# A change to a kernel

A Trainium2 kernel in raw Bass. Each change is traced through the code before it is run; then its result is given, and at the end why.

## The inputs

From the reference program:

~~~python
kernel_name = 'mk_vit_tower_d4_tok_img1024_r4_b042b9'
~~~

The reference program's inputs, by name, type and shape:

~~~text
x: float32 [16, 3, 112, 112]
L0_tok_W1: float32 [768, 256]
L0_tok_b1: float32 [256]
L0_tok_W2: float32 [256, 256]
L0_tok_b2: float32 [256]
L0_attn_Wq: float32 [512, 256]
L0_attn_Wkv_down: float32 [64, 256]
L0_attn_Wk_up: float32 [512, 64]
L0_attn_Wv_up: float32 [512, 64]
L0_attn_Wo: float32 [256, 512]
L0_ffn_Wg: float32 [256, 8]
L0_ffn_Ws1: float32 [256, 512]
L0_ffn_Ws3: float32 [256, 512]
L0_ffn_Ws2: float32 [512, 256]
L0_ffn_We1: float32 [8, 256, 512]
L0_ffn_We3: float32 [8, 256, 512]
L0_ffn_We2: float32 [8, 512, 256]
L1_attn_W1_q: float32 [64, 256]
L1_attn_W2_q: float32 [64, 256]
L1_attn_W1_k: float32 [64, 256]
L1_attn_W2_k: float32 [64, 256]
L1_attn_W_v: float32 [256, 256]
L1_attn_b_v: float32 [256]
L1_attn_W_out: float32 [256, 256]
L1_attn_b_out: float32 [256]
L1_ffn_w1: float32 [1024, 256]
L1_ffn_b1: float32 [1024]
L1_ffn_w2: float32 [256, 1024]
L1_ffn_b2: float32 [256]
L2_attn_Wq: float32 [256, 256]
L2_attn_bq: float32 [256]
L2_attn_Wk: float32 [256, 256]
L2_attn_bk: float32 [256]
L2_attn_Wv: float32 [256, 256]
L2_attn_bv: float32 [256]
L2_attn_Wo: float32 [256, 256]
L2_attn_bo: float32 [256]
L2_attn_conv_w: float32 [16, 16, 3]
L2_attn_conv_b: float32 [16]
L2_ffn_q_proj_w: float32 [128, 256]
L2_ffn_router_w: float32 [48, 128]
L2_ffn_aux_keys: float32 [1024, 128]
L2_ffn_aux_values: float32 [1024, 256]
L2_ffn_reliability_mask: float32 [1024]
L2_ffn_unc_w1: float32 [64, 256]
L2_ffn_unc_b1: float32 [64]
L2_ffn_unc_w2: float32 [1, 64]
L2_ffn_unc_b2: float32 [1]
L2_ffn_gate_w1: float32 []
L2_ffn_gate_bias: float32 []
L3_attn_Wq: float32 [256, 256]
L3_attn_Wk: float32 [256, 256]
L3_attn_Wv: float32 [256, 256]
L3_attn_Wo: float32 [256, 256]
L3_ffn_W_r: float32 [256, 256]
L3_ffn_W_k: float32 [256, 256]
L3_ffn_W_v: float32 [256, 256]
L3_ffn_mu_r: float32 [256]
L3_ffn_mu_k: float32 [256]
~~~

## The kernel

This version passes the check below. Parts that the changes do not touch are left out, as marked.

~~~python
from contextlib import ExitStack
from itertools import zip_longest
import numpy as np
import concourse.bass as bass
from concourse import mybir
ALU = mybir.AluOpType
ACT = mybir.ActivationFunctionType
AX = mybir.AxisListType
F32 = mybir.dt.float32
F16 = mybir.dt.float16
F8 = mybir.dt.float8e4
FR = mybir.dt.float32r
U32 = mybir.dt.uint32
P = 128
IMAGES = 16
TOK = 49
SLOT = 64
PAIR = 2
TILES = IMAGES // PAIR
LANES = 2
STEPS = TILES // LANES
VALID = PAIR * TOK
D = 256
DC = D // P
PATCH = 768
PC = PATCH // P
HEADS = 16
HD = D // HEADS
HPC = P // HD
HPAIRS = HEADS // 2
VW = HD + 1
BIG_HEADS = 8
BIG_HD = 64
BIG_D = BIG_HEADS * BIG_HD
BIG_C = BIG_D // P
BIG_PAIRS = BIG_HEADS // 2
RANK = 64
FF = 512
FFC = FF // P
EXPERTS = 8
BRANCHES = EXPERTS + 1
HALF = IMAGES * TOK // 2
UNITS = FFC * 2
RING = 3
LINES = 6
LC = HEADS * LINES
QFF = 1024
QC = QFF // P
KWIN = 8
KOUT = 6
BLOCKS = 9
KPAD = KOUT * BLOCKS + 2
BLOCKS_A = 5
BOT = 128
RD = 48
RDP = 64
SLOTS = 1024
SC = SLOTS // P
UNC = 64
MASKED = -1e30
EPS = 1e-5
def done(i, lane):
    return i * LANES + (lane + 1)
def tile_of(i, lane):
    return i * LANES + lane
def spread(ap, axis, n):
    out = ap.unsqueeze(axis)
    shape = list(out.shape)
    shape[axis] = n
    return out.broadcast_to(shape)
class Shared:
    def __init__(self, sems, n):
        self.sems, self.base = sems, n * TILES
    def __getitem__(self, name):
        return self.sems[name]
    def done(self, i, lane):
        return i * LANES + (self.base + lane + 1)
class Own:
    def __init__(self, sem):
        self.sem, self.n = sem, 0
class Chain:
    def __init__(self, eng, own, per=0, steps=STEPS):
        self.eng, self.own, self.base, self.per, self.steps = eng, own, own.n, per, steps
        self.i, self.n = 0, own.n
    def enter(self, i):
        self.i, self.n = i, self.base
    def add(self, ins):
        self.n += 1
        ins.then_inc(self.own.sem, 1)
        return self.n
    def wait(self, n):
        self.eng.wait_ge(self.own.sem, self.i * self.per + n if self.per else n)
    def link(self, ins):
        self.wait(self.add(ins))
    def leave(self):
        if not self.per:
            self.own.n = self.n
        elif self.i is not None:
            assert self.n - self.base == self.per, (self.own.sem, self.n - self.base, self.per)
            self.own.n = self.base + self.per * self.steps
def lanes(i):
    return range(LANES) if i is not None else ()
def through(steps):
    for _ in steps:
        pass
def rounds(eng, steps, before):
    through(zip_longest(before, steps(0, None)))
    with eng.Fori(0, STEPS - 1) as i:
        through(steps(i + 1, i))
    return steps(None, STEPS - 1)
def build(nc, a, out, stages=99):
    with ExitStack() as ctx:
        def sb(name, shape, dt=F32):
            return ctx.enter_context(nc.sbuf_tensor(name, shape, dt))
        def sem(name):
            return ctx.enter_context(nc.semaphore(name))
        ps = ctx.enter_context(nc.psum_tensor("ps", [P, 8, 512], F32))
        def bank(lane, k):
            return ps[:, 4 * lane + k, :]
        def banks(lane, k, n):
            return ps[:, 4 * lane + k:4 * lane + k + n, :]
        class Carver:
            def __init__(self, base, size, dt=F32):
                self.base, self.size, self.dt, self.at = base, size, dt, 0
# ... lines 125 to 138 left out
        with nc.sbuf_tensor("experts_lo", [P, RING * expert_words], FR) as experts_lo:
            pass
        experts = sb("experts", [P, RING * expert_words])
        cut = Carver(experts, RING * expert_words)
        expert_up = [cut.take([P, 2, DC, FF]) for _ in range(RING)]
        expert_down = [cut.take([P, FFC, D]) for _ in range(RING)]
        cut = Carver(experts_lo, RING * expert_words, FR)
        up_lo = [cut.take([P, 2, DC, FF], FR) for _ in range(RING)]
        down_lo = [cut.take([P, FFC, D], FR) for _ in range(RING)]
        with nc.sbuf_tensor("up_hi", [P, 2, 2, DC, P], FR) as up_hi:
# ... lines 149 to 151 left out
        LATE = ("memory", "rope", "mix")
        loads = {}
        def load(group, name, view=None, shape=None, dt=F32):
            src = a[name] if view is None else view
            shape = shape or list(src.shape)
            t = late.take(shape, dt) if group in LATE else sb("w_" + name, shape, dt)
            loads.setdefault(group, []).append((t, src))
            return t
        def chunked(name):
            return a[name].rearrange("(c p) n -> p c n", p=P)
        def rows(name, n=P):
            return a[name].unsqueeze(0).broadcast_to([n, a[name].shape[0]])
# ... lines 164 to 224 left out
        def need(eng, group):
            eng.wait_ge(loaded[group], 16 * len(loads[group]))
# ... lines 227 to 250 left out
        with nc.sbuf_tensor("split", [P, split_words], FR) as split:
            pass
        arena = sb("arena", [P, arena_words])
        cut = Carver(padded, 5200)
# ... lines 255 to 265 left out
        def images(ap):
            r = len(ap.shape)
            names = " ".join(f"x{k}" for k in range(r - 1))
            v = ap.rearrange(f"{names} (b s) -> {names} b s", b=PAIR)
            return v[(slice(None),) * r + (slice(0, TOK),)]
        def compact(ap):
            r = len(ap.shape)
            names = " ".join(f"x{k}" for k in range(r - 1))
            return ap.rearrange(f"{names} (b s) -> {names} b s", b=PAIR)
        norm_sems = {k: sem("norm_" + k) for k in ("stats", "veps", "rstd", "xn", "xT_psum", "xT")}
        NORMS = ("big", "experts", "lines", "quant", "conv", "memory", "rope", "mix")
# ... lines 277 to 279 left out
        ATTENTIONS = ("lines", "conv", "rope")
        room_sems = {"room": sem("room")}
        ROOMS = ("big", "lines", "quant", "conv", "memory", "rope", "mix")
        early, late_part = Own(sem("dve_early")), Own(sem("dve_late"))
        own_pool = Own(sem("pool_own"))
        def all_read(dve, room, steps=STEPS):
            dve.wait_ge(room["room"], room.base + LANES * steps + LANES)
        def norm_stats(dve, s, chain, i, src=h, into=None):
            into = meanvar if into is None else into
            for l in range(LANES):
                n = chain.add(nc.vector.bn_stats(stat[:, l], src[:, tile_of(i, l)] if src is h else src[:, l]))
            chain.wait(n)
            nc.vector.memset(spare[:], 0.0)
            for l in range(LANES):
                nc.vector.bn_aggr(into[:, l], stat[:, l]).then_inc(s["stats"], 1)
        def norm_power(pool, s, i, lane):
            pool.wait_ge(s["stats"], s.done(i, lane))
            nc.gpsimd.tensor_tensor(rstd[:, lane, 0:1], meanvar[:, lane, 1:2], eps[:, 0:1],
                                    ALU.add).then_inc(s["veps"], 1)
            pool.wait_ge(s["veps"], s.done(i, lane))
            nc.gpsimd.tensor_tensor(rstd[:, lane, 1:2], rstd[:, lane, 0:1], half_power[:, 0:1],
                                    ALU.pow).then_inc(s["rstd"], 1)
        def norm_apply(dve, s, i, lane):
            dve.wait_ge(s["rstd"], s.done(i, lane))
            nc.vector.tensor_scalar(xn[:, lane], h[:, tile_of(i, lane)], meanvar[:, lane, 0:1],
                                    rstd[:, lane, 1:2], ALU.subtract, ALU.mult).then_inc(s["xn"], 1)
        def norm_turn(pe, s, i, lane):
            pe.wait_ge(s["xn"], s.done(i, lane))
            for c in range(DC):
                mm = pe.transpose(bank(lane, 0)[:, c * P:(c + 1) * P], xn[:, lane, c * P:(c + 1) * P],
                                  ident[:])
            mm.then_inc(s["xT_psum"], 1)
        def norm_keep(act, s, i, lane):
            act.wait_ge(s["xT_psum"], s.done(i, lane))
            nc.scalar.copy(xT[:, lane], bank(lane, 0)[:, 0:D].rearrange("p (c t) -> p c t", c=DC)
                           ).then_inc(s["xT"], 1)
        def norm_keep_twice(act, s, t, i, lane):
            act.wait_ge(s["xT_psum"], s.done(i, lane))
            src = bank(lane, 0)[:, 0:D].rearrange("p (b t) -> p b t", t=SLOT)[:, :, 0:TOK]
            nc.scalar.copy(xD[:, lane].rearrange("p c b j t -> p (c b) j t"), spread(src, 2, 2)
                           ).then_inc(t["xD"], 1)
        def values(pe, s, w, i, lane):
            for b in range(PAIR):
                for c in range(DC):
                    lhs = xD[:, lane, c, b].rearrange("p j t -> p (j t)")
                    mm = pe.matmul(bank(lane, 0)[0:VALID, b * D:(b + 1) * D], lhs, w[:, c],
                                   start=(c == 0), stop=(c == DC - 1))
            mm.then_inc(s["v_psum"], 1)
        def values_keep(act, s, i, before, lane):
            act.wait_ge(s["v_psum"], s.done(i, lane))
            if before is not None:
                act.wait_ge(s["o_psum"], s.done(before, lane))
            v = bank(lane, 0)[0:VALID].rearrange("p (b q j d) -> p b q j d", b=PAIR, j=2, d=HD)
            for j in range(2):
                last = nc.scalar.activation(vbd[:, lane, :, :, j, 0:HD], v[:, :, :, j], ACT.Copy,
                                            scale=vmask[:, j:j + 1])
            last.then_inc(s["v"], 1)
        def softmax_shift(dve, s, chain, sc, probs, i, lane):
            chain.link(nc.vector.tensor_reduce(smax[:, lane], sc, AX.X, ALU.max))
            nc.vector.tensor_tensor(probs, sc, spread(smax[:, lane], 2, TOK),
                                    ALU.subtract).then_inc(s["shifted"], 1)
        def softmax_exp(act, s, probs, scale, i, lane):
            act.wait_ge(s["shifted"], s.done(i, lane))
            nc.scalar.activation(probs, probs, ACT.Exp, scale=scale).then_inc(s["probs"], 1)
        def probs_turn(pe, s, probs, i, lane):
            pe.wait_ge(s["probs"], s.done(i, lane))
            flat = probs.rearrange("p h k -> p (h k)")
            for q in range(HPAIRS):
                mm = pe.transpose(bank(lane, 2 + q // 4)[0:VALID, (q % 4) * P:(q % 4 + 1) * P],
                                  flat[:, q * VALID:(q + 1) * VALID], ident[:])
            mm.then_inc(s["pT_psum"], 1)
        def probs_keep(act, s, pT, i, lane):
            act.wait_ge(s["pT_psum"], s.done(i, lane))
            nc.scalar.copy(pT[:, lane].rearrange("p (g q) t -> p g (q t)", g=2), banks(lane, 2, 2)[0:VALID]
                           ).then_inc(s["pT"], 1)
        def weigh(pe, s, pT, i, lane):
            pe.wait_ge(s["pT"], s.done(i, lane))
            pe.wait_ge(s["v"], s.done(i, lane))
            for b in range(PAIR):
                for q in range(HPAIRS):
                    mm = pe.matmul(bank(lane, 2)[SLOT * b:SLOT * (b + 1), q * 2 * VW:(q + 1) * 2 * VW],
                                   pT[:, lane, q, SLOT * b:SLOT * (b + 1)],
                                   vbd[:, lane, b, q].rearrange("p j d -> p (j d)"),
                                   start=True, stop=True)
            mm.then_inc(s["o_psum"], 1)
        def normalise(dve, s, chain, bias, i, lane):
            dve.wait_ge(s["o_psum"], s.done(i, lane))
            o = bank(lane, 2)[:, 0:HEADS * VW].rearrange("p (h d) -> p h d", h=HEADS)
            chain.link(nc.vector.reciprocal(rden[:, lane], o[:, :, HD]))
            dst = on[:, lane, 0:D].rearrange("p (h d) -> p h d", h=HEADS)
            ins = nc.vector.tensor_tensor(dst, o[:, :, 0:HD], spread(rden[:, lane], 2, HD), ALU.mult)
            if bias is not None:
                chain.link(ins)
                ins = nc.vector.tensor_tensor(on[:, lane, 0:D], on[:, lane, 0:D], bias[:], ALU.add)
            ins.then_inc(s["on"], 1)
        def heads_turn(pe, s, i, lane):
            pe.wait_ge(s["on"], s.done(i, lane))
            for c in range(DC):
                mm = pe.transpose(bank(lane, 3)[:, c * P:(c + 1) * P], on[:, lane, c * P:(c + 1) * P],
                                  ident[:])
            mm.then_inc(s["oT_psum"], 1)
        def heads_keep(act, s, i, lane):
            act.wait_ge(s["oT_psum"], s.done(i, lane))
            nc.scalar.copy(oT[:, lane, 0:DC], bank(lane, 3)[:, 0:D].rearrange("p (c t) -> p c t", c=DC)
                           ).then_inc(s["oT"], 1)
        def project_out(pe, s, w, i, lane):
            pe.wait_ge(s["oT"], s.done(i, lane))
            for c in range(DC):
                mm = pe.matmul(bank(lane, 2)[:, 0:D], oT[:, lane, c], w[:, c],
                               start=(c == 0), stop=(c == DC - 1))
            mm.then_inc(s["y_psum"], 1)
        def residual(dve, s, room, chain, bias, i, lane):
            dve.wait_ge(s["y_psum"], s.done(i, lane))
            n = tile_of(i, lane)
            src = bank(lane, 2)[:, 0:D]
            if bias is not None:
                chain.link(nc.vector.tensor_tensor(y[:, lane], src, bias[:], ALU.add))
                src = y[:, lane]
            nc.vector.tensor_tensor(h[:, n], h[:, n], src, ALU.add).then_inc(room["room"], 1)
        def load_group(sp, g):
            for t, src in loads[g]:
                sp.dma_start(t[:], src).then_inc(loaded[g], 16)
# ... lines 402 to 407 left out
            def sync(sp):
                sp.dma_start(patches[:, 0:2], a["patches"][:, 0:2]).then_inc(patches_in, 16)
                load_group(sp, "tokens")
                sp.dma_start(patches[:, 2:TILES], a["patches"][:, 2:TILES]).then_inc(patches_in, 16)
                for g in ("big", "gate", "lines", "quant", "conv"):
                    if g == "gate":
                        for j in range(RING):
                            sp.dma_start(expert_up[j][:], a["moe_up"][j]).then_inc(weights_in[j], 16)
                            sp.dma_start(expert_down[j][:], a["moe_down"][j]).then_inc(weights_in[j], 16)
                    load_group(sp, g)
# ... lines 418 to 437 left out
            def scalar(act, before):
                need(act, "tokens")
                act.wait_ge(zeroed, 4)
                with act.Fori(0, STEPS) as i:
                    for l in range(LANES):
                        act.wait_ge(u_psum, done(i, l))
                        for m in range(DC):
                            last = nc.scalar.activation(images(hid[:, l, m]),
                                                        compact(bank(l, 0)[:, m * VALID:(m + 1) * VALID]),
                                                        ACT.Silu, bias=b1t[:, m:m + 1])
                        last.then_inc(hid_ready, 1)
            def vector(dve, before):
                need(dve, "tokens")
                with dve.Fori(0, STEPS) as i:
                    for l in range(LANES):
                        dve.wait_ge(y_psum, done(i, l))
                        nc.vector.tensor_tensor(h[:, tile_of(i, l)], bank(l, 1)[:, 0:D], b2t[:],
                                                ALU.add).then_inc(y_room, 1)
                dve.wait_ge(y_room, TILES + LANES)
            def gpsimd(pool):
                nc.gpsimd.memset(rstd[:], 0.0).then_inc(y_room, LANES)
                nc.gpsimd.memset(credit[:], 0.0).then_inc(room_sems["room"], LANES)
            return dict(sync=sync, tensor=tensor, scalar=scalar, vector=vector, gpsimd=gpsimd)
        weights_in = [sem(f"expert_in{j}") for j in range(RING)]
        def big_stage():
# ... lines 463 to 557 left out
            def scalar(act, before):
                need(act, "big")
                def steps(nxt, cur):
                    for l in lanes(nxt):
                        norm_keep(act, s, nxt, l)
                    yield
                    for l in lanes(cur):
# ... lines 565 to 651 left out
            def gpsimd(pool):
                with pool.Fori(0, STEPS) as i:
                    for l in range(LANES):
                        norm_power(pool, s, i, l)
            return dict(tensor=tensor, scalar=scalar, vector=vector, gpsimd=gpsimd)
        def experts_stage():
# ... lines 658 to 689 left out
            def opening(eng, front, before):
                through(zip_longest(before, front(0)))
                with eng.Fori(0, STEPS - 1) as i:
                    through(front(i + 1))
            def sync(sp):
                with sp.Fori(0, BRANCHES // RING - 1) as i:
                    for j in range(RING):
                        sp.wait_ge(e["down"], i * (RING * UNITS) + (j + 1) * UNITS)
                        sp.dma_start(expert_up[j], a["moe_up"][i * RING + (RING + j)]).then_inc(weights_in[j], 16)
                        sp.dma_start(expert_down[j], a["moe_down"][i * RING + (RING + j)]).then_inc(weights_in[j], 16)
                sp.wait_ge(e["down"], BRANCHES * UNITS)
                for g in LATE:
                    load_group(sp, g)
            def tensor(pe, before):
                need(pe, "gate")
                def front(i):
                    yield
                    for l in range(LANES):
                        norm_turn(pe, s, i, l)
                    yield
                    yield
                    for l in range(LANES):
                        pe.wait_ge(s["xT"], s.done(i, l))
                        for c in range(DC):
                            mm = pe.matmul(bank(l, 1)[:, 0:EXPERTS], xT[:, l, c], wg[:, c],
                                           start=(c == 0), stop=(c == DC - 1))
                        mm.then_inc(e["logit_psum"], 1)
# ... lines 717 to 737 left out
                def down(i, unit, j):
                    f, half = unit // 2, unit % 2
                    if half == 0:
                        pe.wait_ge(e["down_split"], i * (RING * FFC) + (j * FFC + f + 1))
                    pe.wait_ge(e["hidden"], i * (RING * UNITS) + (j * UNITS + unit + 1))
                    for m in range(DC):
                        w_hi, w_lo = down_hi[:, f % 2, m * P:(m + 1) * P], down_lo[j][:, f, m * P:(m + 1) * P]
                        for w, x in ((w_hi, hidden_hi), (w_hi, hidden_lo), (w_lo, hidden_hi)):
                            mm = pe.matmul(ps[:, 2 * m + half, 0:HALF], w, x[:, unit % 2], start=False, stop=False)
                    mm.then_inc(e["down"], 1)
# ... lines 748 to 779 left out
            def scalar(act, before):
                need(act, "gate")
                def front(i):
                    for l in range(LANES):
                        act.wait_ge(s["xT_psum"], s.done(i, l))
                        nc.scalar.copy(compact(x_hi[:, :, tile_of(i, l)]),
                                       images(bank(l, 0)[:, 0:D].rearrange("p (c t) -> p c t", c=DC))
                                       ).then_inc(e["x_hi"], 1)
                        norm_keep(act, s, i, l)
                    yield
                opening(act, front, before)
# ... lines 791 to 920 left out
        def small_buffers():
            cut = Carver(arena, arena_words)
            v = {
                "scores": cut.take([P, LANES, HEADS, KPAD]),
                "probs": cut.take([P, LANES, HEADS, TOK]),
                "pT": cut.take([VALID, LANES, HPAIRS, P]),
                "kbd": cut.take([P, LANES, DC * PAIR * HPC * KPAD]),
                "qkT": cut.take([P, LANES, 2 * DC, P]),
            }
            v["qT"] = v["qkT"][:, :, 0:DC]
            v["kT"] = v["qkT"][:, :, DC:]
            return v, cut
        def lines_stage():
# ... lines 934 to 945 left out
            def kbd(lane):
                return v["kbd"][0:LC, lane, 0:PAIR * HEADS * TOK].rearrange(
                    "p (b h k) -> p b h k", b=PAIR, h=HEADS)
# ... lines 949 to 997 left out
            def scalar(act, before):
                need(act, "lines")
                def steps(nxt, cur):
                    for l in lanes(nxt):
                        norm_keep_twice(act, s, t, nxt, l)
                        norm_keep(act, s, nxt, l)
                    for l in lanes(nxt):
                        act.wait_ge(e["qk_psum"], done(nxt, l))
# ... lines 1006 to 1027 left out
            def block_keys(eng, e, i, l, b, name):
                eng.wait_ge(e["kT"], done(i, l))
                keys = v["kT"][0:LC, l, 0, SLOT * b:SLOT * b + TOK]
                (nc.vector if name == "kbd_lo" else nc.gpsimd).tensor_tensor(
                    kbd(l)[:, b], spread(keys, 1, HEADS), spread(line_mask[:], 2, TOK),
                    ALU.mult).then_inc(e[name], 1)
# ... lines 1034 to 1108 left out
        def quant_stage():
# ... lines 1110 to 1116 left out
            QH = QC // 2
# ... lines 1118 to 1146 left out
            def scalar(act, before):
                need(act, "quant")
                def steps(nxt, cur):
                    for l in lanes(cur):
                        act.wait_ge(e["up_lo"], done(cur, l))
                        nc.scalar.copy(spare_act[:, l:l + 1], half_power[:, 0:1])
                        for m in range(QH):
                            last = nc.scalar.activation(images(hq[:, l, m]),
                                                        compact(bank(l, 1)[:, m * VALID:(m + 1) * VALID]),
                                                        ACT.Relu, bias=qb1[:, m:m + 1], saturate=False)
                        last.then_inc(e["h_lo"], 1)
                    yield
                    for l in lanes(nxt):
                        norm_keep(act, s, nxt, l)
                return rounds(act, steps, before)
            def vector(dve, before):
# ... lines 1163 to 1197 left out
            def gpsimd(pool):
                with pool.Fori(0, STEPS) as i:
                    for l in range(LANES):
                        norm_power(pool, s, i, l)
            return dict(tensor=tensor, scalar=scalar, vector=vector, gpsimd=gpsimd)
        def conv_stage():
# ... lines 1204 to 1213 left out
            def kbd(lane, c):
                n = PAIR * HPC * KPAD
                return v["kbd"][:, lane, c * n:(c + 1) * n].rearrange("p (b k h) -> p b k h", b=PAIR, h=HPC)
# ... lines 1217 to 1235 left out
                    yield
                    for l in lanes(nxt):
                        pe.wait_ge(s["xT"], s.done(nxt, l))
                        for side, w in ((1, cwk), (0, cwq)):
                            for m in range(DC):
                                for c in range(DC):
                                    mm = pe.matmul(compact(bank(l, 1)[:, (2 * side + m) * VALID:(2 * side + m + 1) * VALID]),
                                                   w[:, c, m * P:(m + 1) * P], images(xT[:, l, c]),
                                                   start=(c == 0), stop=(c == DC - 1))
                        mm.then_inc(e["qk_psum"], 1)
                    for l in lanes(nxt):
                        pe.wait_ge(t["xD"], t.done(nxt, l))
                        values(pe, t, cwv, nxt, l)
                    yield
                    for l in lanes(cur):
                        probs_turn(pe, t, probs[:, l], cur, l)
                    for l in lanes(cur):
                        weigh(pe, t, pT, cur, l)
                    for l in lanes(cur):
                        heads_turn(pe, t, cur, l)
                    yield
                    for l in lanes(nxt):
                        pe.wait_ge(e["kbd_lo"], done(nxt, l))
                        pe.wait_ge(e["kbd_hi"], done(nxt, l))
                        pe.wait_ge(e["qT"], done(nxt, l))
                        pe.wait_ge(t["v"], t.done(nxt, l))
                        for b in range(PAIR):
                            for c in range(DC):
                                for j in range(BLOCKS):
                                    lhs = kbd(l, c)[:, b, j * KOUT:j * KOUT + KWIN].rearrange("p k h -> p (k h)")
                                    mm = pe.matmul(bank(l, b)[c * SLOT:(c + 1) * SLOT, j * TOK:(j + 1) * TOK],
                                                   lhs, v["qT"][:, l, c, SLOT * b:SLOT * b + TOK],
                                                   start=True, stop=True)
                        mm.then_inc(e["raw_psum"], 1)
                    yield
                    for l in lanes(cur):
                        project_out(pe, t, cwo, cur, l)
                return rounds(pe, steps, before)
            def scalar(act, before):
                need(act, "conv")
                def steps(nxt, cur):
                    for l in lanes(nxt):
                        norm_keep_twice(act, s, t, nxt, l)
                        norm_keep(act, s, nxt, l)
                    yield
                    for l in lanes(cur):
                        softmax_exp(act, t, probs[:, l], 1.0, cur, l)
                    for l in lanes(cur):
                        probs_keep(act, t, pT, cur, l)
                    yield
                    for l in lanes(nxt):
                        values_keep(act, t, nxt, cur, l)
                    yield
                    for l in lanes(cur):
                        heads_keep(act, t, cur, l)
                    yield
                    for l in lanes(nxt):
                        act.wait_ge(e["clear"], 2)
                        act.wait_ge(e["raw_psum"], done(nxt, l))
                        for b in range(PAIR):
                            last = nc.scalar.copy(raw[:, l, b, :, 0:TOK],
                                                  bank(l, b)[:, 0:BLOCKS * TOK].rearrange("p (j q) -> p j q", j=BLOCKS))
                        last.then_inc(e["raw"], 1)
                return rounds(act, steps, before)
            def block_keys(eng, i, l, c, name):
                eng.wait_ge(e["kpad"], done(i, l))
                (nc.vector if name == "kbd_lo" else nc.gpsimd).tensor_tensor(
                    kbd(l, c), spread(kpad[:, l, c], 3, HPC), spread(spread(head_mask[:], 1, KPAD), 1, PAIR),
                    ALU.mult).then_inc(e[name], 1)
            def vector(dve, before):
                need(dve, "conv")
                chain = Chain(dve, early)
                for s3 in range(3):
                    n = chain.add(nc.vector.tensor_tensor(mix[:, s3], spread(taps[:, :, s3], 2, KOUT),
                                                          spread(shifts[:, s3], 1, HEADS), ALU.mult))
                chain.wait(n)
                chain.link(nc.vector.tensor_tensor(mix[:, 0], mix[:, 0], mix[:, 1], ALU.add))
                nc.vector.tensor_tensor(mix[:, 0], mix[:, 0], mix[:, 2], ALU.add).then_inc(e["band"], 1)
                chain.leave()
                first, second = Chain(dve, early, per=LANES), Chain(dve, late_part, per=6 * LANES)
                def steps(nxt, cur):
                    first.enter(nxt)
                    second.enter(cur)
                    if nxt is None:
                        all_read(dve, room, steps=STEPS - 1)
                    if nxt is not None:
                        norm_stats(dve, s, first, nxt)
                    for l in lanes(nxt):
                        norm_apply(dve, s, nxt, l)
                    yield
                    for l in lanes(cur):
                        dve.wait_ge(t["scores"], t.done(cur, l))
                        w = HEADS * KOUT
                        for k0, nb, bk in ((0, BLOCKS_A, 0), (BLOCKS_A, BLOCKS - BLOCKS_A, 1)):
                            n = second.add(nc.vector.tensor_tensor(
                                scores[:, l, :, k0 * KOUT:(k0 + nb) * KOUT].rearrange("p o (j k) -> p j o k", k=KOUT),
                                bank(l, 2 + bk)[:, 0:nb * w].rearrange("p (j o k) -> p j o k", o=HEADS, k=KOUT),
                                spread(spread(cbias[:], 2, KOUT), 1, nb), ALU.add))
                        second.wait(n)
                        softmax_shift(dve, t, second, scores[:, l, :, 0:TOK], probs[:, l], cur, l)
                    yield
                    for l in lanes(nxt):
                        dve.wait_ge(e["qk_psum"], done(nxt, l))
                        dve.wait_ge(e["clear"], 2)
                        qk = bank(l, 1)[:, 0:4 * VALID].rearrange("p (m b k) -> p m b k", m=4, b=PAIR)
                        for c in range(DC):
                            last = nc.vector.tensor_scalar(kpad[:, l, c, :, 1:TOK + 1], qk[:, DC + c], cbk[:, c:c + 1],
                                                           None, ALU.add)
                        last.then_inc(e["kpad"], 1)
                        for c in range(DC):
                            last = nc.vector.tensor_scalar(images(v["qT"][:, l, c]), qk[:, c], cbq[:, c:c + 1],
                                                           float(HD) ** -0.5, ALU.add, ALU.mult)
                        last.then_inc(e["qT"], 1)
                    for l in lanes(nxt):
                        block_keys(dve, nxt, l, 0, "kbd_lo")
                    yield
                    for l in lanes(cur):
                        normalise(dve, t, second, cbv, cur, l)
                    yield
                    yield
                    for l in lanes(cur):
                        residual(dve, t, room, second, cbo, cur, l)
                    first.leave()
                    second.leave()
                    if nxt is None:
                        all_read(dve, room)
                return rounds(dve, steps, before)
            def gpsimd(pool):
                need(pool, "conv")
                pool.wait_ge(norm_sems["stats"], (NORMS.index("conv")) * TILES + 1)
                nc.gpsimd.memset(kpad, 0.0).then_inc(e["clear"], 1)
                nc.gpsimd.memset(raw, 0.0).then_inc(e["clear"], 1)
                with pool.Fori(0, STEPS) as i:
                    for l in range(LANES):
                        norm_power(pool, s, i, l)
                    for l in range(LANES):
                        block_keys(pool, i, l, 1, "kbd_hi")
            return dict(tensor=tensor, scalar=scalar, vector=vector, gpsimd=gpsimd)
        def memory_stage():
            cut = Carver(arena, arena_words)
            scores = cut.take([P, LANES, SLOTS])
            rest = cut.take([P, LANES, SLOTS])
            top = cut.take([P, LANES, 8])
            top_exp = cut.take([P, LANES, 8])
            lowest = cut.take([P, LANES])
            total = cut.take([P, LANES])
            learned = cut.take([P, TILES])
            gate = cut.take([P, TILES])
            mean = cut.take([P, 1])
            cut.at = second_words
            doubt = cut.take([P, TILES, UNC])
            qT = cut.take([BOT, LANES, VALID])
            spread_mv = cut.take([P, LANES, 2])
            logvar = cut.take([P, TILES, 1])
            wT = cut.take([P, LANES, SC, P])
            found = cut.take([P, TILES, D])
            s = Shared(norm_sems, NORMS.index("memory"))
            room = Shared(room_sems, ROOMS.index("memory"))
            e = {k: sem("mem_" + k) for k in (
                "rk_psum", "rk", "q_psum", "q", "rq_psum", "rq", "scores", "rest", "exps", "w", "wT_psum",
                "wT_lo", "wT_hi", "found_psum", "found", "doubt", "logvar", "mean", "added", "learned", "trust",
                "unsure", "gate")}
            def flat(ap):
                return ap.rearrange("p t o -> p (t o)")
            def tensor(pe, before):
                need(pe, "memory")
                pe.wait_ge(ones_set, 1)
                def steps(nxt, cur):
                    for l in lanes(cur):
                        pe.wait_ge(e["rq"], done(cur, l))
                        pe.wait_ge(room["room"], room.done(cur, l))
                        for k in range(2):
                            mm = pe.matmul(bank(l, 2 + k), rqT[0:RDP + 1, l], rkT[:, k * 512:(k + 1) * 512],
                                           start=True, stop=True)
                        mm.then_inc(e["scores"], 1)
                    yield
                    if cur is None:
                        for k in range(2):
                            mm = pe.matmul(bank(0, k)[0:RDP], mrw[:], mkt[:, k * 512:(k + 1) * 512], start=True, stop=True)
                        mm.then_inc(e["rk_psum"], 1)
                        pe.wait_ge(e["rk"], 1)
                    for l in lanes(nxt):
                        norm_turn(pe, s, nxt, l)
                    yield
                    yield
                    for l in lanes(nxt):
                        pe.wait_ge(s["xT"], s.done(nxt, l))
                        for c in range(DC):
                            pe.matmul(bank(l, 1)[:, P:P + UNC], xT[:, l, c], uw1[:, c], start=(c == 0), stop=(c == DC - 1))
                        for c in range(DC):
                            mm = pe.matmul(compact(bank(l, 1)[:, 0:VALID]), mqp[:, c], images(xT[:, l, c]),
                                           start=(c == 0), stop=(c == DC - 1))
                        mm.then_inc(e["q_psum"], 1)
                    yield
                    for l in lanes(cur):
                        pe.wait_ge(e["w"], done(cur, l))
                        for c in range(SC):
                            mm = pe.transpose(bank(l, 2 + c // 4)[:, (c % 4) * P:(c % 4 + 1) * P],
                                              scores[:, l, c * P:(c + 1) * P], ident[:])
                        mm.then_inc(e["wT_psum"], 1)
                    yield
                    for l in lanes(nxt):
                        pe.wait_ge(e["q"], done(nxt, l))
                        pe.matmul(bank(l, 0)[0:RDP, 0:VALID], mrw[:], qT[:, l], start=True, stop=True
                                  ).then_inc(e["rq_psum"], 1)
                    yield
                    for l in lanes(cur):
                        pe.wait_ge(e["wT_lo"], done(cur, l))
                        pe.wait_ge(e["wT_hi"], done(cur, l))
                        for c in range(SC):
                            mm = pe.matmul(bank(l, 2)[:, 0:D], wT[:, l, c], mvv[:, c],
                                           start=(c == 0), stop=(c == SC - 1))
                        mm.then_inc(e["found_psum"], 1)
                through(rounds(pe, steps, before))
                pe.wait_ge(e["logvar"], 1)
                pe.wait_ge(e["found"], 1)
                pe.matmul(bank(0, 1)[:, 0:TILES], counted[:], flat(logvar), start=True, stop=True).then_inc(e["mean"], 1)
            def scalar(act, before):
                need(act, "memory")
                def steps(nxt, cur):
                    if cur is None:
                        act.wait_ge(e["rk_psum"], 1)
                        nc.scalar.mul(rkT[0:RDP].rearrange("p (g n) -> p g n", g=2), banks(0, 0, 2)[0:RDP],
                                      float(RD) ** -0.5).then_inc(e["rk"], 1)
                    for l in lanes(nxt):
                        norm_keep(act, s, nxt, l)
                    yield
                    for l in lanes(cur):
                        act.wait_ge(e["rest"], done(cur, l))
                        nc.scalar.activation(scores[:, l].rearrange("p (g n) -> p g n", g=2), banks(l, 2, 2), ACT.Exp,
                                             bias=lowest[:, l:l + 1])
                        nc.scalar.activation(top_exp[:, l], top[:, l], ACT.Exp, bias=lowest[:, l:l + 1],
                                             accum_out=total[:, l:l + 1]).then_inc(e["exps"], 1)
                    for l in lanes(cur):
                        act.wait_ge(e["wT_psum"], done(cur, l))
                        nc.scalar.copy(wT[:, l, 0:4], bank(l, 2).rearrange("p (c t) -> p c t", c=4)
                                       ).then_inc(e["wT_lo"], 1)
                through(rounds(act, steps, before))
                act.wait_ge(e["found"], 1)
                nc.scalar.activation(flat(logvar), flat(logvar), ACT.Ln, bias=one[:, 0:1]).then_inc(e["logvar"], 1)
                nc.scalar.activation(doubt, doubt, ACT.Gelu).then_inc(e["doubt"], 1)
                act.wait_ge(e["learned"], 1)
                nc.scalar.activation(learned, learned, ACT.Sigmoid, bias=scalars[:, 0:1]).then_inc(e["trust"], 1)
                act.wait_ge(e["unsure"], 1)
                nc.scalar.activation(gate, flat(logvar), ACT.Sigmoid, scale=scalars[:, 1:2], bias=scalars[:, 2:3]
                                     ).then_inc(e["gate"], 1)
            def vector(dve, before):
                need(dve, "memory")
                first, second = Chain(dve, early, per=5 * LANES + 1), Chain(dve, late_part, per=3 * LANES)
                def steps(nxt, cur):
                    first.enter(nxt)
                    second.enter(cur)
                    if nxt is None:
                        all_read(dve, room, steps=STEPS - 1)
                    if nxt is not None:
                        norm_stats(dve, s, first, nxt)
                    yield
                    for l in lanes(cur):
                        dve.wait_ge(e["scores"], done(cur, l))
                        scored = banks(l, 2, 2).rearrange("p g n -> p (g n)")
                        nc.vector.memset(spare_late[:, l:l + 1], 0.0)
                        n = second.add(nc.vector.max(top[:, l], scored))
                        second.wait(n)
                        second.add(nc.vector.tensor_scalar(lowest[:, l:l + 1], top[:, l, 0:1], -1.0, None, ALU.mult))
                        nc.vector.match_replace(rest[:, l], top[:, l], scored, MASKED).then_inc(e["rest"], 1)
                    yield
                    for l in lanes(nxt):
                        norm_apply(dve, s, nxt, l)
                    yield
                    for l in lanes(cur):
                        dve.wait_ge(e["exps"], done(cur, l))
                        nc.vector.scalar_tensor_tensor(out=scores[:, l], in0=rest[:, l], scalar=0.5 * MASKED,
                                                       in1=scores[:, l], op0=ALU.is_lt, op1=ALU.mult
                                                       ).then_inc(e["w"], 1)
                    yield
                    for l in lanes(nxt):
                        dve.wait_ge(e["q_psum"], done(nxt, l))
                        first.add(nc.vector.tensor_tensor(doubt[:, tile_of(nxt, l)], bank(l, 1)[:, P:P + UNC], ub1[:], ALU.add))
                        nc.vector.tensor_copy(qT[:, l], bank(l, 1)[:, 0:VALID]).then_inc(e["q"], 1)
                    yield
                    for l in lanes(cur):
                        dve.wait_ge(e["wT_psum"], done(cur, l))
                        nc.vector.tensor_copy(wT[:, l, 4:8], bank(l, 3).rearrange("p (c t) -> p c t", c=4)
                                              ).then_inc(e["wT_hi"], 1)
                    yield
                    for l in lanes(nxt):
                        dve.wait_ge(e["rq_psum"], done(nxt, l))
                        nc.vector.tensor_copy(images(rqT[0:RDP, l]), compact(bank(l, 0)[0:RDP, 0:VALID])).then_inc(e["rq"], 1)
                    for l in lanes(nxt):
                        dve.wait_ge(s["xn"], s.done(nxt, l))
                        n = first.add(nc.vector.bn_stats(stat[:, l], xn[:, l]))
                    if nxt is not None:
                        first.wait(n)
                        first.add(nc.vector.memset(spare[:], 0.0))
                    for l in lanes(nxt):
                        n = first.add(nc.vector.bn_aggr(spread_mv[:, l], stat[:, l]))
                    if nxt is not None:
                        first.wait(n)
                    for l in lanes(nxt):
                        first.add(nc.vector.tensor_copy(logvar[:, tile_of(nxt, l)], spread_mv[:, l, 1:2]))
                    yield
                    for l in lanes(cur):
                        dve.wait_ge(e["found_psum"], done(cur, l))
                        second.link(nc.vector.reciprocal(total[:, l:l + 1], total[:, l:l + 1]))
                        nc.vector.tensor_scalar(found[:, tile_of(cur, l)], bank(l, 2)[:, 0:D], total[:, l:l + 1], None,
                                                ALU.mult).then_inc(room["room"], 1)
                    first.leave()
                    second.leave()
                    if nxt is None:
                        all_read(dve, room)
                through(rounds(dve, steps, before))
                chain = Chain(dve, early)
                chain.add(nc.vector.memset(spare[:], 0.0))
                nc.vector.memset(mean, 0.0).then_inc(e["found"], 1)
                dve.wait_ge(e["doubt"], 1)
                chain.link(nc.vector.tensor_tensor(doubt, doubt, spread(uw2[:], 1, TILES), ALU.mult))
                nc.vector.tensor_reduce(learned, doubt, AX.X, ALU.add).then_inc(e["learned"], 1)
                dve.wait_ge(e["mean"], 1)
                chain.link(nc.vector.tensor_reduce(mean, bank(0, 1)[:, 0:TILES], AX.X, ALU.add))
                chain.link(nc.vector.tensor_scalar(mean, mean, 1e-6, None, ALU.add))
                chain.link(nc.vector.reciprocal(mean, mean))
                chain.link(nc.vector.tensor_scalar(flat(logvar), flat(logvar), mean, 0.5, ALU.mult, ALU.mult))
                dve.wait_ge(e["trust"], 1)
                chain.link(nc.vector.scalar_tensor_tensor(out=flat(logvar), in0=learned, scalar=2.5, in1=flat(logvar),
                                                          op0=ALU.mult, op1=ALU.add))
                nc.vector.tensor_scalar(flat(logvar), flat(logvar), 0.0, 5.0, ALU.max, ALU.min).then_inc(e["unsure"], 1)
                dve.wait_ge(e["gate"], 1)
                chain.link(nc.vector.tensor_tensor(found, found, spread(gate, 2, D), ALU.mult))
                dve.wait_ge(e["added"], TILES)
                chain.link(nc.vector.tensor_tensor(h[:], h[:], found, ALU.add))
                chain.leave()
            def gpsimd(pool):
                with pool.Fori(0, STEPS) as i:
                    for l in range(LANES):
                        norm_power(pool, s, i, l)
                    for l in range(LANES):
                        pool.wait_ge(s["xn"], s.done(i, l))
                        nc.gpsimd.tensor_tensor(h[:, tile_of(i, l)], h[:, tile_of(i, l)], xn[:, l], ALU.add
                                                ).then_inc(e["added"], 1)
            return dict(tensor=tensor, scalar=scalar, vector=vector, gpsimd=gpsimd)
        def rope_stage():
            v, cut = small_buffers()
            scores, probs, pT = v["scores"], v["probs"], v["pT"]
            turned = cut.take([P, LANES, 2 * D])
            swapped = cut.take([P, LANES, 2 * D])
            s = Shared(norm_sems, NORMS.index("rope"))
            t = Shared(attention_sems, ATTENTIONS.index("rope"))
            room = Shared(room_sems, ROOMS.index("rope"))
            e = {k: sem("rope_" + k) for k in ("qk_psum", "turned", "qkT_psum", "kT", "kbd_lo", "kbd_hi")}
            def kbd(lane, c):
                n = PAIR * HPC * TOK
                return v["kbd"][:, lane, c * n:(c + 1) * n].rearrange("p (b h k) -> p b h k", b=PAIR, h=HPC)
            def tensor(pe, before):
                need(pe, "rope")
                def steps(nxt, cur):
                    for l in lanes(cur):
                        pe.wait_ge(e["kbd_lo"], done(cur, l))
                        pe.wait_ge(e["kbd_hi"], done(cur, l))
                        pe.wait_ge(room["room"], room.done(cur, l))
                        for b in range(PAIR):
                            for c in range(DC):
                                mm = pe.matmul(bank(l, 2 + c)[SLOT * b:SLOT * (b + 1), 0:HPC * TOK],
                                               v["qT"][:, l, c, SLOT * b:SLOT * (b + 1)],
                                               kbd(l, c)[:, b].rearrange("p h k -> p (h k)"), start=True, stop=True)
                        mm.then_inc(t["scores"], 1)
                    for l in lanes(cur):
                        pe.wait_ge(t["v"], t.done(cur, l))
                    yield
                    for l in lanes(nxt):
                        norm_turn(pe, s, nxt, l)
                    yield
                    yield
                    for l in lanes(nxt):
                        pe.wait_ge(s["xT"], s.done(nxt, l))
                        for c in range(DC):
                            mm = pe.matmul(bank(l, 1), xT[:, l, c], rwqk[:, c], start=(c == 0), stop=(c == DC - 1))
                        mm.then_inc(e["qk_psum"], 1)
                    for l in lanes(nxt):
                        pe.wait_ge(t["xD"], t.done(nxt, l))
                        values(pe, t, rwv, nxt, l)
                    yield
                    for l in lanes(cur):
                        probs_turn(pe, t, probs[:, l], cur, l)
                    for l in lanes(cur):
                        weigh(pe, t, pT, cur, l)
                    for l in lanes(cur):
                        heads_turn(pe, t, cur, l)
                    yield
                    for l in lanes(nxt):
                        pe.wait_ge(e["turned"], done(nxt, l))
                        for k in range(2 * DC):
                            mm = pe.transpose(bank(l, 1)[:, k * P:(k + 1) * P], turned[:, l, k * P:(k + 1) * P], ident[:])
                        mm.then_inc(e["qkT_psum"], 1)
                    yield
                    for l in lanes(cur):
                        project_out(pe, t, rwo, cur, l)
                return rounds(pe, steps, before)
            def scalar(act, before):
                need(act, "rope")
                def steps(nxt, cur):
                    for l in lanes(nxt):
                        norm_keep_twice(act, s, t, nxt, l)
                        norm_keep(act, s, nxt, l)
                    yield
                    for l in lanes(cur):
                        softmax_exp(act, t, probs[:, l], float(HD) ** -0.5, cur, l)
                    for l in lanes(cur):
                        probs_keep(act, t, pT, cur, l)
                    yield
                    for l in lanes(nxt):
                        values_keep(act, t, nxt, cur, l)
                    yield
                    for l in lanes(cur):
                        heads_keep(act, t, cur, l)
                    yield
                    for l in lanes(nxt):
                        act.wait_ge(e["qkT_psum"], done(nxt, l))
                        nc.scalar.copy(v["qkT"][:, l], bank(l, 1).rearrange("p (c t) -> p c t", t=P)
                                       ).then_inc(e["kT"], 1)
                return rounds(act, steps, before)
            def block_keys(eng, i, l, c, name):
                eng.wait_ge(e["kT"], done(i, l))
                (nc.vector if name == "kbd_lo" else nc.gpsimd).tensor_tensor(
                    kbd(l, c), spread(images(v["kT"][:, l, c]), 2, HPC),
                    spread(spread(head_mask[:], 2, TOK), 1, PAIR), ALU.mult).then_inc(e[name], 1)
# ... lines 1661 to 1707 left out
            def gpsimd(pool):
                need(pool, "rope")
                with pool.Fori(0, STEPS) as i:
                    for l in range(LANES):
                        norm_power(pool, s, i, l)
                    for l in range(LANES):
                        block_keys(pool, i, l, 1, "kbd_hi")
# ... lines 1715 to 1730 left out
            def mu(ap, side):
                return spread(spread(ap[:, side * DC:(side + 1) * DC], 2, PAIR), 3, TOK)
            def blocks(ap):
                return ap.rearrange("p (c b) k -> p c b k", b=PAIR)
            def sync(sp):
                with sp.Fori(0, STEPS) as i:
                    for l in range(LANES):
                        for b in range(PAIR):
                            sp.wait_ge(e["h"], done(i, l))
                            sp.dma_start(out[i * (LANES * PAIR) + (PAIR * l + b)],
                                         h[SLOT * b:SLOT * b + TOK, tile_of(i, l)]).then_inc(stored, 16)
                sp.wait_ge(stored, 16 * IMAGES)
# ... lines 1743 to 1822 left out
            def gpsimd(pool):
                with pool.Fori(0, STEPS) as i:
                    for l in range(LANES):
                        norm_power(pool, s, i, l)
# ... lines 1827 to 1830 left out
        def run(eng, name):
            before = ()
            for part in parts:
                if name in ("sync", "gpsimd"):
                    if name in part:
                        part[name](eng)
                else:
                    before = part[name](eng, before) or ()
            through(before)
# ... lines 1840 to 1860 left out
        def _(pool):
            nc.gpsimd.memset(padded[:], 0.0).then_inc(zeroed, 1)
            nc.gpsimd.memset(half_power[:], -0.5).then_inc(zeroed, 1)
            nc.gpsimd.memset(eps[:], EPS).then_inc(zeroed, 1)
            nc.gpsimd.memset(one[:], 1.0).then_inc(zeroed, 1)
            pool.wait_ge(zeroed, 4)
            nc.gpsimd.memset(rqT[RDP:RDP + 1], 1.0).then_inc(ones_set, 1)
            pool.wait_ge(ones_set, 1)
            run(pool, "gpsimd")
        @block.tensor
        def _(pe):
            run(pe, "tensor")
        @block.scalar
        def _(act):
            run(act, "scalar")
        @block.vector
        def _(dve):
            dve.wait_ge(zeroed, 4)
            run(dve, "vector")
            if stages >= 9:
                return
            nc.vector.tensor_copy(y[:, 0, 0:1], h[:, 0, 0:1]).then_inc(final_ready, 1)
def lay_out(x):
    f = np.float32
    t = {k: np.asarray(v) for k, v in x.items()}
    def turned(w):
        return np.ascontiguousarray(w.T)
    def column(v):
        v = v.reshape(-1, v.shape[-1] // P, P).transpose(2, 0, 1)
        return np.ascontiguousarray(v)
# ... lines 1891 to 1895 left out
    def by_chunk(w):
        return w.reshape(BIG_HEADS, BIG_HD, -1)[order].reshape(BIG_D, -1)
# ... lines 1898 to 1905 left out
    for b in range(PAIR):
        causal[SLOT * b:SLOT * b + TOK] = np.where(k[None] <= k[:, None], 0.0, MASKED)
        cos[SLOT * b:SLOT * b + TOK] = np.cos(angle)
        sin[SLOT * b:SLOT * b + TOK] = np.sin(angle) * np.tile([-1, 1], HD // 2)
# ... lines 1910 to 1921 left out
    return {
# ... lines 1923 to 1931 left out
        "ramp": np.tile(np.arange(EXPERTS, dtype=f), (P, 1)),
# ... lines 1933 to 1959 left out
def kernel(**inputs):
    import concourse.bacc as bacc
    from concourse.bass_utils import run_bass_kernel_spmd
    nc = bacc.Bacc("TRN2", target_bir_lowering=False, num_devices=1)
    arrays, a = {}, {}
    for name, v in lay_out(inputs).items():
        arrays["in_" + name] = v
        a[name] = nc.dram_tensor("in_" + name, v.shape, mybir.dt.from_np(v.dtype), kind="ExternalInput").ap()
    out = nc.dram_tensor("out_h", (IMAGES, TOK, D), F32, kind="ExternalOutput").ap()
    build(nc, a, out)
    r = run_bass_kernel_spmd(nc, [arrays], core_ids=[0])
    return r.results[0]["out_h"]
~~~

## The check

Each version is built for the chip and then run in the instruction-level simulator with its race detector on. The run must end, and the outputs must be finite and agree with the reference within bounds. A version can fail by a data race, a semaphore race, a deadlock, NaN or inf, wrong values, a read of memory that it has not written, or a refusal by the build. The simulator fills memory that was never written with NaN and refuses most reads of bytes that still belong to an earlier tile. The race detector takes semaphore waits and drains, with what follows from them, as order. Queue order serves between TensorE's matmuls and transposes, except in the row-tile case below; on another engine it does not order a compute instruction's write after an earlier compute instruction's read, whatever the distance. It also counts as data races, when nothing orders them, two engines on one PSUM bank and 32-partition quadrant, reads included; two matmuls from different row tiles of one tiling mode into one bank and quadrant; and two Pool instructions in which different Q7 cores both read or both write the same 16 partitions, the cores being counted from each operand's start partition. A wait on an engine's compute instruction covers its earlier compute instructions. Most reads of SBUF or PSUM bytes last written under another tensor's name are refused, padding included.

## Change 1, to the kernel above

~~~diff
--- before.py
+++ after.py
@@ -1418,6 +1418,8 @@
                         norm_turn(pe, s, nxt, l)
                     yield
                     yield
+                    yield
+                    yield
                     for l in lanes(nxt):
                         pe.wait_ge(s["xT"], s.done(nxt, l))
                         for c in range(DC):
@@ -1457,15 +1459,16 @@
                         act.wait_ge(e["rk_psum"], 1)
                         nc.scalar.mul(rkT[0:RDP].rearrange("p (g n) -> p g n", g=2), banks(0, 0, 2)[0:RDP],
                                       float(RD) ** -0.5).then_inc(e["rk"], 1)
-                    for l in lanes(nxt):
-                        norm_keep(act, s, nxt, l)
-                    yield
                     for l in lanes(cur):
                         act.wait_ge(e["rest"], done(cur, l))
                         nc.scalar.activation(scores[:, l].rearrange("p (g n) -> p g n", g=2), banks(l, 2, 2), ACT.Exp,
                                              bias=lowest[:, l:l + 1])
                         nc.scalar.activation(top_exp[:, l], top[:, l], ACT.Exp, bias=lowest[:, l:l + 1],
                                              accum_out=total[:, l:l + 1]).then_inc(e["exps"], 1)
+                    yield
+                    for l in lanes(nxt):
+                        norm_keep(act, s, nxt, l)
+                    yield
                     for l in lanes(cur):
                         act.wait_ge(e["wT_psum"], done(cur, l))
                         nc.scalar.copy(wT[:, l, 0:4], bank(l, 2).rearrange("p (c t) -> p c t", c=4)
~~~

### Trace

1. The hunks, all inside `memory_stage`.
 - Hunk 1 (`tensor`): two more `yield` between `norm_turn(pe, s, nxt, l)` and the `xT` wait. The matmuls behind it write bank(l,1), 4 and later bank(l,0), and step `q_psum` and `rq_psum`.
 - Hunk 2 (`scalar`): the `cur` Exp pair (waits `rest`; reads banks(l,2,2), `top`, `lowest`; writes `scores`, `top_exp`, `total`; steps `exps`) moves ahead of `norm_keep` for `nxt` (waits `xT_psum`, reads bank(l,0), writes `xT`). One more `yield` separates them.

2. What does a yield change? `rounds` drains `steps(i + 1, i)` with `through`, so inside the loop yields emit nothing. They count only in `zip_longest(before, steps(0, None))`, where conv's tail `steps(None, 3)` interleaves with memory's opening, conv first in each round. The memory tail is drained by `through(rounds(...))`, so rope sees no generator from it. No instruction is added or removed.

3. ACT at the boundary. Round 0: the rk `mul`. Round 1: conv `softmax_exp` and `probs_keep`, then memory `norm_keep` for tiles 0 and 1. Round 3: conv `heads_keep`. So `norm_keep` now stands behind `pT_psum`, which PE's conv `probs_turn` must supply. Does PE reach that before it needs `xT`?

4. PE at the boundary. The start of conv's `steps` is partly left out; the visible part puts `probs_turn`, `weigh`, `heads_turn` one yield after the qk part, and `project_out` two yields later. With scores and `norm_turn` in front as in rope, these are rounds 4 and 6. Memory now has rk and `norm_turn` in round 1, the q matmuls in round 5, rq in round 7. The order is rk, `norm_turn`, `probs_turn`, `weigh`, `heads_turn`, q, `project_out`, rq. With the q matmuls still in round 3, PE would wait on `xT` ahead of `probs_turn` and make a cycle; the two yields put them behind it.

5. DVE at the boundary, unchanged: round 0 `norm_stats`; 1 conv softmax; 2 `norm_apply`; 3 conv `normalise`; 4 waits `q_psum`; 5 conv `residual`; 6 waits `rq_psum`. Does round 4 block anything that q needs? PE's `heads_turn` before q needs `on`, given in round 3. q needs `xT`, from ACT after `probs_keep`. `residual` needs `y_psum`, whose `project_out` follows q on PE and needs `oT`, from `heads_keep` after `norm_keep`. rq needs `q` from DVE round 4. The chain runs forward throughout.

6. The loop, first trip nxt=1, cur=0. PE: scores(0), `norm_turn`(1), q(1), wT(0), rq(1), found(0). DVE: stats(1), max and `match_replace`(0) giving `rest`, `norm_apply`(1), then waits `exps`(0). ACT: Exp(0), `norm_keep`(1), `wT_lo`(0). Exp needs only `rest`, before any need for tile 1's `xT`. No cycle; the middle trip (2,1) and the last (3,2) have the same shape. The tail (None,3) leaves Exp then `wT_lo`.

7. Does the earlier Exp overwrite `scores` while PE transposes the previous weights? `rest`(cur) follows `e["scores"]`(cur), stepped by a PE matmul behind those transposes and completing after them. `total` of the previous trip is read by DVE's `found` operation, earlier on the engine that steps `rest`. Both close.

8. PSUM banks 2 and 3: ACT's Exp reads after `match_replace` through `rest`; PE's transposes wait `w`, which waits `exps`. As the Trainium skill states for PSUM, engines collide per bank and quadrant, reads included; these accesses are chained.

9. Banks 0 and 1: the later `norm_keep` reads bank(l,0), and the rq matmul rewrites it only through `xT`, `q_psum`, `q`. Next trip's `norm_turn` waits `xn`, issued on DVE after its bank 0 copy. The delayed boundary q writes bank 1, while conv's remaining PE work uses banks 2 and 3. rk's banks 0 and 1 are released by `pe.wait_ge(e["rk"], 1)`.

10. `xT` itself: its rewrite waits `xT_psum`(nxt), whose transposes follow the previous q matmuls on PE. The Trainium skill's TensorE page says matmuls start and complete in program order, so that increment covers those reads.

11. Counts: every `then_inc` and `done` value is kept, and each semaphore keeps its sole producer. Memory's `Chain` totals are on DVE, untouched. No new buffer or operand appears.

12. Forecast: a pass. The riskiest change is `norm_keep` behind conv's `probs_keep`; it is closed by the q wait `pe.wait_ge(s["xT"], s.done(nxt, l))` now lying after `probs_turn`. The remaining doubt is conv's unprinted yield count.

Verdict before the run: it passes the check (chance of passing: 91 in 100).

### Result

The version passed the check.

## Why change 1 passed

A near version deadlocked:

~~~text
DeadlockException: Deadlock detected!
simulate(): machine quiescent with 60 timeline(s) still parked — deadlock:
  core 0 I-2682: parked on SemWait { wait: SyncWait { sync_type: semaphore, id: 117, ant_name: Some("norm_xT"), wait_mode: sem_ge_imm, wait_value: Some(41), wait_reg: None }, receive_overhead_ns: 29 }
  core 0 I-3785: parked on SemWait { wait: SyncWait { sync_type: semaphore, id: 124, ant_name: Some("small_pT_psum"), wait_mode: sem_ge_imm, wait_value: Some(15), wait_reg: None }, receive_overhead_ns: 8 }
[cut]
~~~

From that version to this one:

~~~diff
--- before.py
+++ after.py
@@ -1419,4 +1419,6 @@
                     yield
                     yield
+                    yield
+                    yield
                     for l in lanes(nxt):
                         pe.wait_ge(s["xT"], s.done(nxt, l))
~~~

The likeliest place to break was the conv-to-memory hand-over, where `zip_longest(before, steps(0, None))` interleaves conv's tail with memory's opening, conv first in each round. Hunk 2 puts memory's `norm_keep` on ACT behind conv's `probs_keep`. PE must therefore issue `probs_turn` before it waits for memory's `xT`. The two added `yield` lines ensure this: `pe.wait_ge(s["xT"], s.done(nxt, l))` moves from round 3 to round 5, while `probs_turn` is in round 4 (a count resting partly on conv's unprinted opening).

The near version lacks only those two lines. Its message parks one instruction on `norm_xT` 41 and one on `small_pT_psum` 15. Memory is sixth in `NORMS`, so 5 × 8 + 1 = 41: lane 0 of memory's first trip. Conv is second in `ATTENTIONS`, so 8 + 3 × 2 + 1 = 15: lane 0 of conv's last trip. The message names no engine; by the code the first is PE's wait and the second ACT's in `probs_keep`. PE waits for `norm_keep`, queued behind `probs_keep`, which waits for `probs_turn`, queued behind PE's wait.

The deciding rule is the order of issue: each engine issues its instructions in program order, so a wait holds everything behind it. Inside the `Fori` the yields emit nothing.

On a chip. No chip run of this version is shown, and a pass in the simulator leaves that open.

The trace in hindsight. The forecast was right. Step 4 decided it: it placed q behind `probs_turn` and predicted the cycle that the near version ran into; step 3 supplied the ACT side. Some details are false or loose. Step 1 says the matmuls "write bank(l,1), 4". `bank(l,1)` is physical banks 1 and 5; bank 4 is `bank(1,0)`, written by the rq matmul. Its "One more `yield` separates them" is loose: one `yield` stood between the Exp pair and `norm_keep` before too, and the extra one stands between `norm_keep` and the `wT` copy. In step 6, "tile 1's `xT`" should be trip 1's, that is tiles 2 and 3. In step 11, "sole producer" does not hold for `room`, which Pool's `credit` memset steps as well as DVE; the change leaves both alone. Nothing later rests on these. Steps 4 and 9 rest partly on conv's left-out opening of `steps`, inferred from rope. The pass and the near deadlock, parked at 41 and 15, settle the doubt about conv's yield count as far as this order goes: without the two yields the wait stands ahead of `probs_turn`, with them behind.

To carry over. When an engine's work moves across a yield in generators interleaved by `zip_longest`, number the rounds of both stages on every engine at the hand-over, and check that no engine waits for a result queued elsewhere behind a wait on its own later instruction.
